# A change to a kernel

A Trainium2 kernel in raw Bass. Each change is traced through the code before it is run; then its result is given, and at the end why.

## The inputs

From the reference program:

~~~python
kernel_name = 'mk_vit_tower_d1_tok_img1024_r4_7b8331'
~~~

The reference program's inputs, by name, type and shape:

~~~text
x: float32 [8, 512, 256, 4]
L0_tok_weight: float32 [256, 4]
L0_tok_weighted_sum: float32 [256, 256]
L0_attn_qkv_w: float32 [768, 256]
L0_attn_qkv_b: float32 [768]
L0_attn_out_w: float32 [256, 256]
L0_attn_out_b: float32 [256]
L0_ffn_Wg: float32 [256, 8]
L0_ffn_bg: float32 [8]
L0_ffn_W1: float32 [8, 256, 1024]
L0_ffn_b1: float32 [8, 1024]
L0_ffn_W2: float32 [8, 1024, 256]
L0_ffn_b2: float32 [8, 256]
~~~

## The kernel

This version passes the check below. Parts that the changes do not touch are left out, as marked.

~~~python
from contextlib import ExitStack
import concourse.bass as bass
from concourse import mybir
F32 = mybir.dt.float32
F32R = mybir.dt.float32r
F16 = mybir.dt.float16
I32 = mybir.dt.int32
ALU = mybir.AluOpType
ACT = mybir.ActivationFunctionType
AX = mybir.AxisListType
P = 128
BATCHES = 8
TOKENS = 512
TT = TOKENS // P
D = 256
DK = D // P
TAPS = 4
XK = D * TAPS // P
HEADS = 16
HD = D // HEADS
GROUPS = HEADS // 4
QKV = 3 * D
EXPERTS = 8
HIDDEN = 1024
# ... lines 25 to 31 stand in the diff
SCORE_SCALE = HD ** -0.5
ONE_BITS = 127 << 23
EXPONENT = 0x7F800000
RSQRT_GUESS = 0x5F3759DF
TOP = 2.0 ** 14
FLOOR = 2.0 ** -40
def attention_order():
# ... lines 39 to 48 stand in the diff
        steps.append((first + PACE * (2 * u + 3) + 0.1, "weigh", u))
    for g in range(GROUPS):
        steps += [(first + PACE * (8 * (g + 1) + 1) + 0.15, "out_copy", g),
                  (first + PACE * (8 * (g + 1) + 3) + 0.2, "out_turn", g)]
# ... lines 53 to 59 stand in the diff
    return steps
PACE = 0.67
MIX = [1.2, 2.7, 4.2, 5.7]
PIECES = 4
def bodies():
    attention = attention_order()
# ... lines 66 to 78 stand in the diff
                while waiting:
                    order.append(waiting.pop(0)[1:])
                if hand and c == CHUNKS:
                    order.append(("hand_x", 0))
            if c >= LAG:
                order.append(("f2", c - LAG))
                if (c - LAG) % HM == HM - 1:
# ... lines 86 to 101 stand in the diff
        self.sem, self.per_batch = sem, per_batch
    def at(self, batch, count):
        return batch * self.per_batch + count
def wait(eng, signal, batch, count):
    value = signal.at(batch, count)
    if not (isinstance(value, int) and value <= 0):
        eng.wait_ge(signal.sem, value)
class Chain:
    def __init__(self, sem):
        self.sem, self.per_batch, self.count = sem, None, 0
# ... lines 112 to 115 left out
    def link(self, eng, ins):
        ins.then_inc(self.sem, 1)
        self.count += 1
        base = 0 if self.per_batch is None else self.batch * self.per_batch
        eng.wait_ge(self.sem, base + self.count)
def build(nc, x_t, mix_w, mix_sum_t, qkv_w_t, qkv_b, out_w_t, out_b, gate_w, gate_b, w1, b1_t, w2, b2,
# ... lines 122 to 125 left out
    with ExitStack() as ctx:
        def sb(name, shape, dt=F32):
            return ctx.enter_context(nc.sbuf_tensor(name, shape, dt))
        def bank(name):
            return ctx.enter_context(nc.psum_tensor(name, [P, 512], F32))
        def sem(name):
            return ctx.enter_context(nc.semaphore(name))
        def signal(name, per_batch):
            return Signal(sem(name), per_batch)
        ident = sb("ident", [P, P])
# ... lines 136 to 138 left out
        outw = sb("outw", [P, 2, DK, D], F32R)
        qkvb = sb("qkvb", [P, QKV])
        outb = sb("outb", [P, D])
        gatew = sb("gatew", [P, DK, EXPERTS])
        gateb = sb("gateb", [P, EXPERTS])
        b2sb = sb("b2sb", [EXPERTS, D])
        b1raw = sb("b1raw", [P, EXPERTS, HM])
# ... lines 146 to 148 left out
        unscale = sb("unscale", [P, EXPERTS])
        raw = sb("raw", [P, 4096])
        w1s = [sb(f"w1s{i}", [P, 2, DK, HIDDEN], F16) for i in range(2)]
        w2s = [sb(f"w2s{i}", [P, 2, HM, D], F16) for i in range(2)]
# ... lines 153 to 160 stand in the diff
        stack = sb("stack", [P, 2, HEADS, 4, HD], F16)
        qt = sb("qt", [P, HEADS // 2, TOKENS], F16)
        kt = sb("kt", [P, HEADS // 2, TOKENS], F16)
        v1 = sb("v1", [P, TT, HEADS, 2, HD])
# ... lines 165 to 170 stand in the diff
        mean = sb("mean", [P, TT])
        var = sb("var", [P, TT])
        gap = sb("gap", [P, TT])
        ss = sb("ss", [P, TT, 2 * HEADS])
        y1 = sb("y1", [P, TT * 2 * HEADS])
# ... lines 176 to 187 stand in the diff
        gw = sb("gw", [P, TT, EXPERTS])
        gs = sb("gs", [P, TT])
        accn = sb("accn", [P, TT, D])
# ... lines 191 to 194 left out
        mx = sb("mx", [P, 3])
# ... lines 196 to 200 left out
        bank_s = [bank(f"bank_s{i}") for i in range(2)]
        bank_m = bank("bank_m")
        bank_o = bank("bank_o")
# ... lines 204 to 209 stand in the diff
        proj_in = sem("proj_in")
# ... lines 211 to 217 stand in the diff
        scale_v = Chain(sem("scale_v"))
        parts_hi = sem("parts_hi")
        parts_lo = sem("parts_lo")
# ... lines 221 to 229 left out
        ln1_turned = signal("ln1_turned", TT)
        ln1_hi = signal("ln1_hi", TT)
        ln1_lo = signal("ln1_lo", TT)
# ... lines 233 to 242 stand in the diff
        exped = signal("exped", 4 * UNITS)
        weighed = signal("weighed", UNITS)
        o_out = signal("o_out", GROUPS)
        o_turned = signal("o_turned", GROUPS)
        att_out = signal("att_out", GROUPS)
        att_turned = signal("att_turned", TT)
        att_hi = signal("att_hi", TT)
        att_lo = signal("att_lo", TT)
        projected = signal("projected", TT)
        h2_out = signal("h2_out", TT)
        ln2_out = signal("ln2_out", TT)
        ln2_turned = signal("ln2_turned", TT)
        ln2_wide = signal("ln2_wide", 2 * TT)
        ln2_lo = signal("ln2_lo", TT)
        gated = signal("gated", TT)
        logit = signal("logit", 1)
# ... lines 259 to 261 left out
        gt_out = signal("gt_out", 1)
        b2_done = signal("b2_done", 2)
        att_v = Chain(sem("att_v"))
        accn_ready = signal("accn_ready", 2)
# ... lines 266 to 271 left out
        gate_unscaled = signal("gate_unscaled", EXPERTS)
        acc_done = signal("acc_done", EXPERTS * TT)
        stored = signal("stored", 16)
# ... lines 275 to 280 stand in the diff
            cut = slice(1024 * quarter, 1024 * (quarter + 1))
            return (w[:, part].rearrange("p k n -> p (k n)")[:, cut],
                    raw[:, 2048 * half:2048 * (half + 1)][:, cut], scl[:, half:half + 1])
# ... lines 284 to 302 left out
        def _(sp):
            def load_x(b, tiles):
                for t in tiles:
                    wait(sp, x_lo, b, 2 * (t - 1))
                    wait(sp, x_hi, b, 2 * (t - 1))
                    sp.dma_start(xraw[t % 2][:], x_t[b * TT + t]).then_inc(x_in[t % 2].sem, 16)
            sp.dma_start(sums, mix_sum_t.rearrange("(k p) o -> p k o", p=P)).then_inc(mix_in, 16)
            sp.dma_start(taps, mix_w.partition_broadcast(P)).then_inc(mix_in, 16)
# ... lines 311 to 316 left out
            for dst, src in ((ident, unit), (qkvb, qkv_b.partition_broadcast(P)), (cos, rope_cos), (sin, rope_sin),
                             (outb, out_b.partition_broadcast(P)), (gatew, gate_w.rearrange("(k p) e -> p k e", p=P)),
                             (gateb, gate_b.partition_broadcast(P)), (b1raw, b1_t), (b2sb, b2)):
                sp.dma_start(dst[:], src).then_inc(consts_in, 16)
# ... lines 321 to 333 stand in the diff
                sp.dma_start(w1_parts[e], w1s[e % 2][:]).then_inc(parts_out[e % 2], 16)
                sp.dma_start(w2_parts[e], w2s[e % 2][:]).then_inc(parts_out[e % 2], 16)
            def load_expert(b, e):
                s = e % 2
                wait(sp, z_ready, b, HM * (e - 1))
                sp.dma_start(w1s[s][:], w1_parts[e]).then_inc(w1_in[s].sem, 16)
                wait(sp, f2_done, b, HM * (e - 1))
                sp.dma_start(w2s[s][:], w2_parts[e]).then_inc(w2_in[s].sem, 16)
            def store(b):
                wait(sp, acc_done, b, EXPERTS * TT)
                sp.dma_start(out[b].rearrange("(t p) d -> p t d", p=P), acc[:]).then_inc(stored.sem, 16)
# ... lines 345 to 376 left out
            sp.wait_ge(stored.sem, 16 * BATCHES)
        @block.gpsimd
        def _(pool):
            def steps(stage, n, fb, ab):
                if stage == "f1":
                    wait(pool, h_hi, fb, 2 * (n + 1))
# ... lines 383 to 392 stand in the diff
                    pool.tensor_tensor(resid[:], resid[:], outb[:].unsqueeze(1).broadcast_to([P, TT, D]),
                                       ALU.add).then_inc(resid_biased.sem, 1)
            pool.memset(v1[:, :, :, 1, :], 1.0).then_inc(pool_consts, 1)
            pool.wait_ge(consts_in, 16 * 9)
            pool.tensor_copy(ident16[:], ident[:]).then_inc(pool_consts, 1)
            run(pool, steps)
        @block.scalar
        def _(act):
            def copy(out_ap, in_ap):
                return act.activation(out_ap, in_ap, ACT.Copy)
            for i in range(2):
                act.wait_ge(mix_made, i + 1)
                copy(flat_mix[0][:, half_mix[i]], made[:, half_mix[i]]).then_inc(set_hi, 1)
            def split_x(b, t):
                wait(act, x_in[t % 2], b, 16 * (t // 2 + 1))
                for half in range(2):
                    wait(act, x_used, b, 2 * (t - 1) + half + 1)
                    copy(xh[:, half_x[half]], xraw[t % 2][:, half_x[half]]).then_inc(x_hi.sem, 1)
            def steps(stage, n, fb, ab):
                if stage == "split":
                    split_x(ab, n)
                elif stage == "projections":
                    act.wait_ge(proj_in, 32)
                    copy(qkvw[:, 0].rearrange("p k n -> p (k n)"), raw_qkv).then_inc(set_hi, 1)
# ... lines 417 to 435 stand in the diff
                        wait(act, weighed, ab, u - 1)
                    for j in range(2):
                        wait(act, scored, ab, 2 * n + j + 1)
                        act.activation(probs[u % 2][:, 2 * half + j, :], score_bank(2 * n + j, fb is None)[:, :], ACT.Exp,
                                       scale=SCORE_SCALE).then_inc(exped.sem, 1)
                elif stage == "out_copy":
                    wait(act, weighed, ab, 4 * (n + 1))
                    wait(act, o_turned, ab, n)
# ... lines 444 to 465 stand in the diff
                    wait(act, h_lo, fb, n - 1)
                    act.activation(h32[n % 2][:], bank_h[n % 2][:, :], ACT.Relu,
                                   bias=b1s[:, e, m:m + 1]).then_inc(h_hi.sem, 1)
                    wait(act, f2_done, fb, n - HBUFS + 1)
                    act.activation(hh[n % HBUFS][:], bank_h[n % 2][:, :], ACT.Relu,
                                   bias=b1s[:, e, m:m + 1]).then_inc(h_hi.sem, 1)
                elif stage == "parts":
                    e, p = divmod(n, PIECES)
                    act.wait_ge(scales, e + 1)
                    if e >= 2 and p == 0:
                        act.wait_ge(parts_out[e % 2], 32 * (e // 2))
                        wait(act, z_ready, 0, HM * (e - 1))
                    if e >= 2 and p == PIECES // 2:
                        wait(act, f2_done, 0, HM * (e - 1))
                    high, cut, scale = piece(n, 0)
                    act.activation(high, cut, ACT.Copy, scale=scale).then_inc(parts_hi, 1)
            run(act, steps)
        @block.tensor
        def _(pe):
            def parts(out_ap, high, low, w, lo_w, start=True, stop=True):
                n = len(high)
                for k in range(n):
                    pe.matmul(out_ap, high[k], w[k], start=start and k == 0, stop=False, skip_group_check=True)
                    pe.matmul(out_ap, high[k], lo_w[k], start=False, stop=False, skip_group_check=True)
# ... lines 490 to 498 stand in the diff
                    wait(pe, mixed_out, ab, 2 * (n - 1))
                    if n == 0 and fb is None:
                        pe.wait_ge(set_lo, 2)
                    if n < 2:
                        wait(pe, accn_ready, ab, 0)
                    for half in range(2):
# ... lines 505 to 507 left out
                        last = parts(bank_s[n % 2][:, 0:D], [xh[:, k, :] for k in ks], [xl[:, k, :] for k in ks],
                                     [mix[:, 0, k, :] for k in ks], [mix[:, 1, k, :] for k in ks],
                                     start=half == 0, stop=half == 1)
# ... lines 511 to 522 stand in the diff
                    wait(pe, mixed_out, ab, 2 * TT)
# ... lines 524 to 550 stand in the diff
                        wait(pe, qt_out, ab, TT)
                        wait(pe, kt_out, ab, TT)
                    for j in range(2):
                        h = 4 * g + 2 * half + j
                        lo = 64 * j
                        wait(pe, exped, ab, 2 * n + j - (3 if fb is None else 1))
                        pe.matmul(score_bank(2 * n + j, fb is None)[:, :], kt[lo:lo + 64, h // 2, tile * P:(tile + 1) * P],
                                  qt[lo:lo + 64, h // 2, :], start=True, stop=True).then_inc(scored.sem, 1)
                elif stage == "weigh":
                    g, tile = divmod(n, TT)
# ... lines 561 to 567 stand in the diff
                        h = 4 * g + j
                        last = pe.matmul(bank_o[32 * j:32 * j + 32, :],
                                         v1[:, tile, h, :, :].rearrange("p s d -> p (s d)"),
                                         probs[n % 2][:, j, :], start=(tile == 0), stop=(tile == TT - 1),
                                         skip_group_check=True)
                    last.then_inc(weighed.sem, 1)
                elif stage == "out_turn":
                    wait(pe, o_out, ab, n + 1)
                    wait(pe, att_out, ab, n)
                    wait(pe, ln1_lo, ab, TT)
                    for t in range(TT):
                        last = pe.transpose(turn_ps[:, t, :], osb[:, t * P:(t + 1) * P], ident[:])
# ... lines 580 to 607 stand in the diff
                    wait(pe, gweight, ab, 1)
                    wait(pe, ln2_wide, ab, 2 * TT)
                    for t in range(TT):
                        last = pe.transpose(bank_m[0:EXPERTS, t * P:(t + 1) * P], wg[:, t, :], ident[:])
                    last.then_inc(gturned.sem, 1)
                elif stage == "bias2":
                    wait(pe, gt_out, ab, 1)
                    wait(pe, h2_out, ab, TT)
                    for t in range(TT):
                        last = pe.matmul(bank_s[t // 2][:, t % 2 * D:(t % 2 + 1) * D], wt[:, t * P:(t + 1) * P],
# ... lines 618 to 620 left out
                elif stage == "f1":
# ... lines 622 to 630 left out
                    for k in range(DK):
                        for wp, xp in ((0, 0), (0, 1), (1, 0)):
                            last = pe.matmul(bank_h[n % 2][:, :], w[:, wp, k, m * P:(m + 1) * P], x16[:, xp, k, :],
# ... lines 634 to 636 left out
                elif stage == "f2":
# ... lines 638 to 644 left out
                    for t in range(TT):
# ... lines 646 to 648 left out
                        high, low = hh[n % HBUFS][:, t * P:(t + 1) * P], hl[n % HBUFS][:, t * P:(t + 1) * P]
# ... lines 650 to 652 left out
                        last = pe.matmul(o, low, w[:, 0, m, :], start=False, stop=(m == HM - 1),
# ... lines 654 to 657 left out
        def _(dve):
            dve.wait_ge(mix_in, 32)
            rows = made.rearrange("p (k o) -> p k o", o=D)
            for i in range(2):
                for k in range(XK // 2 * i, XK // 2 * (i + 1)):
                    ins = dve.tensor_tensor(rows[:, k, :], sums[:, k % DK, :], taps[:, k // DK, :], ALU.mult)
                ins.then_inc(mix_made, 1)
            for i in range(2):
                dve.wait_ge(set_hi, i + 1)
                dve.tensor_tensor(flat_mix[1][:, half_mix[i]], made[:, half_mix[i]],
                                  flat_mix[0][:, half_mix[i]].bitcast(F32), ALU.subtract).then_inc(set_lo, 1)
            def rsqrt(v, n):
                a, b, c = y1[:, 0:n], y2[:, 0:n], y3[:, 0:n]
                att_v.link(dve, dve.tensor_scalar(b.bitcast(I32), v.bitcast(I32), 1, None,
# ... lines 672 to 678 stand in the diff
            def norm_scale(b):
                dve.tensor_tensor(gap[:], stats[:, :, 0, 1], stats[:, :, 1, 1], ALU.subtract)
                dve.tensor_tensor(mean[:], stats[:, :, 0, 1], stats[:, :, 1, 1], ALU.add)
                att_v.link(dve, dve.tensor_tensor(var[:], stats[:, :, 0, 2], stats[:, :, 1, 2], ALU.add))
# ... lines 683 to 687 left out
            def steps(stage, n, fb, ab):
# ... lines 689 to 697 left out
                elif stage == "projections":
                    for w, cut in ((qkvw, raw_qkv), (outw, raw_out)):
                        high, low = (w[:, part].rearrange("p k n -> p (k n)") for part in range(2))
                        dve.wait_ge(set_hi, 3 if w is qkvw else 4)
                        dve.tensor_tensor(low, cut, high.bitcast(F32), ALU.subtract).then_inc(set_lo, 1)
                elif stage == "mix":
                    wait(dve, x_used, ab, 2 * (n + 1))
                    dve.tensor_copy(resid[:, n, :], bank_s[n % 2][:, 0:D]).then_inc(mixed_out.sem, 1)
                    dve.bn_stats(stats[:, n].rearrange("p h s -> p (h s)"), bank_s[n % 2][:, 0:D])\
                       .then_inc(mixed_out.sem, 1)
                elif stage == "ln1":
# ... lines 709 to 712 left out
                    wait(dve, ln2_turned, ab, 0)
                    for t in range(TT):
                        dve.tensor_scalar(normed[:, t, :], resid[:, t, :], mean[:, t:t + 1], y1[:, t:t + 1],
# ... lines 716 to 723 stand in the diff
                    if n == 0:
                        wait(dve, weighed, ab, 0)
                    att_v.link(dve, dve.tensor_tensor(qk[:, n, :], bank_s[0][:, :], qkvb[:, 0:2 * D], ALU.add))
                    dve.tensor_tensor(v1[:, n, :, 0, :], bank_s[1][:, 0:D].rearrange("p (h d) -> p h d", d=HD),
                                      qkvb[:, 2 * D:QKV].rearrange("p (h d) -> p h d", d=HD), ALU.add)\
# ... lines 729 to 739 stand in the diff
                    sines = sin[:, n, :].rearrange("p (f two) -> p f two", two=2)
                    for side in range(2):
# ... lines 742 to 776 stand in the diff
                    att_v.link(dve, dve.reciprocal(rc[:], rows[:, :, :, HD]))
                    if n == 0:
                        wait(dve, att_turned, ab, 0)
                    dve.tensor_tensor(att[:, :, n * 4 * HD:(n + 1) * 4 * HD].rearrange("p t (j d) -> p t j d", d=HD),
                                      rows[:, :, :, 0:HD], rc[:].unsqueeze(3).broadcast_to([P, TT, 4, HD]),
# ... lines 782 to 789 stand in the diff
                    wait(dve, resid_biased, ab, 1)
                    wait(dve, handed_acc, ab, 0)
                    ins = dve.tensor_tensor(accn[:, n, :], bank_s[n % 2][:, 0:D], resid[:, n, :], ALU.add)
                    ins.then_inc(h2_out.sem, 1)
                    wait(dve, h2_out, ab, n + 1)
                    att_v.link(dve, dve.bn_stats(stats[:, n].rearrange("p h s -> p (h s)"), accn[:, n, :]))
                elif stage == "ln2":
                    norm_scale(ab)
                    wait(dve, ln1_turned, ab, TT)
                    for t in range(TT):
                        dve.tensor_scalar(normed[:, t, :], accn[:, t, :], mean[:, t:t + 1], y1[:, t:t + 1],
                                          ALU.subtract, ALU.mult).then_inc(ln2_out.sem, 1)
# ... lines 802 to 812 stand in the diff
                    att_v.link(dve, dve.tensor_scalar(pg[:], eg[:], 1.0, None, ALU.add))
                    att_v.link(dve, dve.reciprocal(pg[:], pg[:]))
                    wait(dve, gturned, ab, 0)
                    flat = [z[:].rearrange("p t e -> p (t e)") for z in (wg, lg, pg)]
# ... lines 817 to 819 left out
                    dve.tensor_copy(gwn[:], wg[:]).then_inc(accn_ready.sem, 1)
                elif stage == "bias2":
                    wait(dve, b2_done, ab, 2)
                    for s in range(2):
                        cut = accn[:, 2 * s:2 * s + 2, :].rearrange("p t d -> p (t d)")
                        ins = dve.tensor_tensor(cut, bank_s[s][:, :], cut, ALU.add)
                    ins.then_inc(accn_ready.sem, 1)
                elif stage == "hand_x":
                    if fb is not None:
                        wait(dve, z_ready, fb, CHUNKS)
# ... lines 830 to 839 stand in the diff
                    wait(dve, f2_done, fb, HM * (n + 1))
                    wait(dve, handed_acc, fb, 2)
                    wait(dve, acc_done, fb, TT * n)
                    dve.tensor_scalar(gs[:], gw[:, :, n], unscale[:, n:n + 1], None, ALU.mult)\
                       .then_inc(gate_unscaled.sem, 1)
                    wait(dve, gate_unscaled, fb, n + 1)
                    for t in range(TT):
                        dve.scalar_tensor_tensor(acc[:, t, :], bank_f[t // 2][:, t % 2 * D:(t % 2 + 1) * D],
# ... lines 848 to 859 stand in the diff
                    dve.wait_ge(parts_hi, n + 1)
                    high, _, _ = piece(n, 0)
                    low, cut, scale = piece(n, 1)
                    dve.scalar_tensor_tensor(low, cut, scale, high, ALU.mult, ALU.subtract).then_inc(parts_lo, 1)
            def make_scales(e):
                link = scale_v.link
                dve.wait_ge(maxima_all, e + 1)
# ... lines 867 to 890 left out
def kernel(**inputs):
# ... lines 892 to 918 left out
    for name, a in laid.items():
        a = _np.ascontiguousarray(a)
        arrays[f"in_{name}_dram"] = a
        args.append(nc.dram_tensor(f"in_{name}_dram", a.shape, _mybir.dt.from_np(a.dtype), kind="ExternalInput").ap())
    for n, (shape, dtype) in enumerate(_OUTS):
        dt = _mybir.dt.from_np(_np.dtype(dtype))
        args.append(nc.dram_tensor(f"out_{n}_dram", shape, dt, kind="ExternalOutput").ap())
# ... lines 926 to 929 left out
~~~

## The check

Each version is built for the chip and then run in the instruction-level simulator with its race detector on. The run must end, and the outputs must be finite and agree with the reference within bounds. A version can fail by a data race, a semaphore race, a deadlock, NaN or inf, wrong values, a read of memory that it has not written, or a refusal by the build. The simulator fills memory that was never written with NaN and refuses most reads of bytes that still belong to an earlier tile.

## Change 1, to the kernel above

~~~diff
--- before.py
+++ after.py
@@ -25,7 +25,7 @@
 HM = HIDDEN // P
 CHUNKS = EXPERTS * HM
 LAG = 2
-HBUFS = 4
+HBUFS = 3
 UNITS = GROUPS * TT
 LN_EPS = 1e-5
 NORM_EPS = 1e-12
@@ -39,10 +39,10 @@
     steps = []
     for t in range(TT):
         steps += [(MIX[max(t - 2, 0)] + 0.4 if t > 1 else 0.3 * (t + 1), "split", t), (MIX[t], "mix", t),
-                  (8 + 1.5 * t, "ln1_turn", t), (9 + 1.5 * t, "qkv", t), (9.6 + 1.5 * t, "rotate", t),
-                  (17 + 1.5 * t, "stack", t), (18.5 + 1.5 * t, "qk_turn", t)]
+                  (8 + 1.5 * t, "ln1_turn", t), (9.55 + 1.5 * t, "qkv", t), (9.6 + 1.5 * t, "rotate", t),
+                  (16.2 + 1.5 * t, "unit", t), (17.6 + 1.5 * t, "stack", t), (19 + 1.5 * t, "qk_turn", t)]
     steps += [(6.2, "ln1", 0), (15, "qk_norm", 0)]
-    first = 24.2
+    first = 24.6
     for n in range(2 * UNITS):
         steps.append((first + PACE * n, "scores", n))
     for u in range(UNITS):
@@ -53,7 +53,7 @@
     tail = first + PACE * (2 * UNITS + 4) + 1
     for t in range(TT):
         steps += [(tail + t, "att_turn", t), (tail + t + 1.1, "project", t), (tail + 7.6 + 0.8 * t, "ln2_turn", t),
-                  (tail + 8.3 + 0.8 * t, "logits", t)]
+                  (tail + 8.5 + 0.8 * t, "logits", t)]
     steps += [(tail + 5.2, "ln2", 0), (tail + 11.2, "gates", 0), (tail + 12.7, "gates_turn", 0),
               (tail + 13.7, "bias2", 0)]
     steps.sort(key=lambda s: s[0])
@@ -66,13 +66,15 @@
     prep = [(0.4 + 0.9 * p, "parts", PIECES + p) for p in range(PIECES)]
     for e in range(2, EXPERTS):
         start = HM * (e - 1)
-        prep += [(start + 0.3, "maxima", e), (start + 1.4, "scales", e)]
+        prep += [(start - 1.3, "maxima", 2 * e), (start + 0.3, "maxima", 2 * e + 1), (start + 0.9, "scales", e)]
         prep += [(start + at, "parts", PIECES * e + p) for p, at in enumerate((2.3, 3.1, 3.9, 4.7))]
     def merge(waiting, hand):
         waiting, order = sorted(waiting, key=lambda s: s[0]), []
         for c in range(CHUNKS + LAG):
             if c < CHUNKS:
                 order.append(("f1", c))
+                if c == HM // 2:
+                    order.append(("hand_acc", 0))
                 while waiting and waiting[0][0] < c + 0.5:
                     order.append(waiting.pop(0)[1:])
             else:
@@ -86,16 +88,16 @@
                     order.append(("acc", (c - LAG) // HM))
             while waiting and waiting[0][0] < c + 1:
                 order.append(waiting.pop(0)[1:])
-        return order + [("hand_acc", 0)] * hand
+        return order
     between = {("split", 2): [("projections", 0)],
-               ("scores", 3): [("maxima", 0), ("scales", 0)],
+               ("scores", 3): [("maxima", 0), ("maxima", 1), ("scales", 0)],
                ("scores", 7): [("parts", 0)], ("scores", 11): [("parts", 1)],
                ("scores", 15): [("parts", 2)], ("scores", 19): [("parts", 3)],
-               ("scores", 31): [("maxima", 1), ("scales", 1)]}
+               ("scores", 31): [("maxima", 2), ("maxima", 3), ("scales", 1)]}
     first = []
     for step in attention:
         first += [step[1:]] + between.get(step[1:], [])
-    first += [("hand_x", 0), ("hand_acc", 0)]
+    first.append(("hand_x", 0))
     return first, merge(attention + prep, True), merge(attention, True), merge([], False)
 class Signal:
     def __init__(self, sem, per_batch):
@@ -153,8 +155,8 @@
         xraw = [sb(f"xraw{i}", [P, XK, P]) for i in range(2)]
         resid = sb("resid", [P, TT, D])
         normed = sb("normed", [P, TT, D])
-        turned_h = sb("turned_h", [P, DK, P], F32R)
-        turned_l = sb("turned_l", [P, DK, P], F32R)
+        turned_h = sb("turned_h", [P, 2, DK, P], F32R)
+        turned_l = sb("turned_l", [P, 2, DK, P], F32R)
         qk = sb("qk", [P, TT, 2 * D])
         tmp_a = sb("tmp_a", [P, 2 * D])
         tmp_b = sb("tmp_b", [P, 2 * D])
@@ -165,6 +167,7 @@
         probs = [sb(f"probs{i}", [P, 4, TOKENS]) for i in range(2)]
         xh = sb("xh", [P, XK, P], F32R)
         xl = sb("xl", [P, XK, P], F32R)
+        squares = probs[0][:, 0, :]
         osb = tmp_b
         att = normed
         stats = sb("stats", [P, TT, 2, 3])
@@ -176,12 +179,12 @@
         y2 = sb("y2", [P, TT * 2 * HEADS])
         y3 = sb("y3", [P, TT * 2 * HEADS])
         rc = sb("rc", [P, TT, 4])
-        wide = sb("wide", [P, DK, P])
+        wide = sb("wide", [P, 2, DK, P])
         lg = sb("lg", [P, TT, EXPERTS])
         eg = sb("eg", [P, TT, EXPERTS])
         pg = sb("pg", [P, TT, EXPERTS])
         wg = sb("wg", [P, TT, EXPERTS])
-        wt = sb("wt", [EXPERTS, TOKENS])
+        wt = tmp_a[0:EXPERTS, :]
         x16n = sb("x16n", [P, 2, DK, TOKENS], F16)
         x16 = sb("x16", [P, 2, DK, TOKENS], F16)
         gwn = sb("gwn", [P, TT, EXPERTS])
@@ -204,6 +207,7 @@
         bank_h = [bank(f"bank_h{i}") for i in range(2)]
         bank_f = [bank(f"bank_f{i}") for i in range(2)]
         turn_ps = bank_m[:, :].rearrange("p (k t) -> p k t", t=P)
+        tile_ps = [b[:, 0:DK * P].rearrange("p (k t) -> p k t", t=P) for b in (bank_m, bank_o)]
         consts_in = sem("consts_in")
         pool_consts = sem("pool_consts")
         mix_in = sem("mix_in")
@@ -211,7 +215,7 @@
         mix_made = sem("mix_made")
         set_hi = sem("set_hi")
         set_lo = sem("set_lo")
-        raw_in = sem("raw_in")
+        raw_in = [sem(f"raw_in{i}") for i in range(2)]
         maxima = sem("maxima")
         maxima_all = sem("maxima_all")
         scales = sem("scales")
@@ -233,10 +237,12 @@
         resid_biased = signal("resid_biased", 1)
         qkv_done = signal("qkv_done", TT)
         qkv_out = signal("qkv_out", 2 * TT)
+        squared = signal("squared", TT)
+        summed = signal("summed", TT)
         qk_unit = signal("qk_unit", TT)
-        stack_hi = signal("stack_hi", TT)
+        stack_hi = signal("stack_hi", 2 * TT)
         stack_ready = signal("stack_ready", 2 * TT)
-        stack_turned = signal("stack_turned", TT)
+        stack_turned = signal("stack_turned", 2 * TT)
         qt_out = signal("qt_out", TT)
         kt_out = signal("kt_out", TT)
         scored = signal("scored", 4 * UNITS)
@@ -275,6 +281,11 @@
         block = ctx.enter_context(nc.Block())
         def score_bank(n, alone):
             return ([bank_s[0], bank_s[1], bank_h[0], bank_h[1]] if alone else bank_s)[n % (4 if alone else 2)]
+        def stack_slots(t, a):
+            high, low = ((stack[:, 0, :, 0:4:2, :], stack[:, 0, :, 1:4:2, :]) if a == 0 else
+                         (stack[:, 1, :, 0:2, :], stack[:, 1, :, 2:4, :]))
+            values = (tmp_a, tmp_b)[t % 2][:, a * D:(a + 1) * D].rearrange("p (h d) -> p h d", d=HD)
+            return high, low, values.unsqueeze(2).broadcast_to([P, HEADS, 2, HD])
         def piece(p, part):
             half, quarter = divmod(p % PIECES, PIECES // 2)
             w = (w2s if half else w1s)[p // PIECES % 2]
@@ -321,13 +332,15 @@
             load_x(0, [2, 3])
             def load_raw(e):
                 if e:
-                    sp.wait_ge(parts_lo, PIECES * e)
+                    sp.wait_ge(parts_lo, PIECES * (e - 1) + PIECES // 2)
                 else:
                     sp.wait_ge(set_lo, 4)
                 sp.dma_start(raw[:, 0:2048].rearrange("p (k n) -> p k n", k=DK),
-                             w1[e].rearrange("(k p) n -> p k n", p=P)).then_inc(raw_in, 16)
+                             w1[e].rearrange("(k p) n -> p k n", p=P)).then_inc(raw_in[0], 16)
+                if e:
+                    sp.wait_ge(parts_lo, PIECES * e)
                 sp.dma_start(raw[:, 2048:4096].rearrange("p (k n) -> p k n", k=HM),
-                             w2[e].rearrange("(k p) n -> p k n", p=P)).then_inc(raw_in, 16)
+                             w2[e].rearrange("(k p) n -> p k n", p=P)).then_inc(raw_in[1], 16)
             def store_parts(e):
                 sp.wait_ge(parts_hi, PIECES * (e + 1))
                 sp.wait_ge(parts_lo, PIECES * (e + 1))
@@ -383,10 +396,11 @@
                     wait(pool, f2_done, fb, n - HBUFS + 1)
                     pool.tensor_tensor(hl[n % HBUFS][:], h32[n % 2][:], hh[n % HBUFS][:], ALU.subtract)\
                         .then_inc(h_lo.sem, 1)
-                elif stage == "maxima":
-                    pool.wait_ge(maxima, 3 * (n + 1))
-                    if n:
-                        pool.wait_ge(scales, n)
+                elif stage == "maxima" and n % 2:
+                    e = n // 2
+                    pool.wait_ge(maxima, 3 * (e + 1))
+                    if e:
+                        pool.wait_ge(scales, e)
                     pool.partition_all_reduce(mxr[:], mx[:], P, bass.bass_isa.ReduceOp.max).then_inc(maxima_all, 1)
                 elif stage == "qkv" and n == TT - 1:
                     wait(pool, ln1_out, ab, TT)
@@ -417,19 +431,28 @@
                     copy(outw[:, 0].rearrange("p k n -> p (k n)"), raw_out).then_inc(set_hi, 1)
                 elif stage == "ln1_turn":
                     wait(act, ln1_turned, ab, n + 1)
-                    wait(act, qkv_done, ab, n)
+                    if n >= 2:
+                        wait(act, qkv_done, ab, n - 1)
                     wait(act, projected, ab, 0)
-                    copy(turned_h[:], turn_ps[:, 0:DK, :]).then_inc(ln1_hi.sem, 1)
+                    copy(turned_h[:, n % 2], tile_ps[n % 2]).then_inc(ln1_hi.sem, 1)
+                elif stage == "rotate":
+                    wait(act, qkv_out, ab, 2 * (n + 1))
+                    wait(act, summed, ab, n)
+                    wait(act, weighed, ab, 0)
+                    act.activation(squares, qk[:, n, :], ACT.Square).then_inc(squared.sem, 1)
                 elif stage == "stack":
                     wait(act, qk_unit, ab, n + 1)
-                    wait(act, stack_turned, ab, n)
-                    copy(stack[:, :, :, 0, :], tmp_a[:].rearrange("p (a h d) -> p a h d", a=2, d=HD))\
-                        .then_inc(stack_hi.sem, 1)
+                    for a in range(2):
+                        wait(act, stack_turned, ab, 2 * (n - 1) + a + 1)
+                        high, _, unit_qk = stack_slots(n, a)
+                        copy(high, unit_qk).then_inc(stack_hi.sem, 1)
                 elif stage == "qk_turn":
-                    wait(act, stack_turned, ab, n + 1)
-                    wait(act, scored, ab, 0)
-                    copy(qt[:, :, n * P:(n + 1) * P],
-                         bank_s[0][:, :].bitcast(F16).rearrange("p (h t) -> p h t", t=P)).then_inc(qt_out.sem, 1)
+                    for a, (dst, done) in enumerate(((qt, qt_out), (kt, kt_out))):
+                        wait(act, stack_turned, ab, 2 * n + a + 1)
+                        if a == 0:
+                            wait(act, scored, ab, 0)
+                        copy(dst[:, :, n * P:(n + 1) * P],
+                             bank_s[a][:, :].bitcast(F16).rearrange("p (h t) -> p h t", t=P)).then_inc(done.sem, 1)
                 elif stage == "scores":
                     u, half = divmod(n, 2)
                     if half == 0:
@@ -444,22 +467,24 @@
                     copy(osb[:], bank_o[:, :]).then_inc(o_out.sem, 1)
                 elif stage == "att_turn":
                     wait(act, att_turned, ab, n + 1)
-                    wait(act, projected, ab, n)
+                    if n >= 2:
+                        wait(act, projected, ab, n - 1)
                     wait(act, qkv_done, ab, TT)
-                    copy(turned_h[:], turn_ps[:, 0:DK, :]).then_inc(att_hi.sem, 1)
+                    copy(turned_h[:, n % 2], tile_ps[n % 2]).then_inc(att_hi.sem, 1)
                 elif stage == "ln2_turn":
                     wait(act, ln2_turned, ab, n + 1)
-                    wait(act, gated, ab, n)
-                    wait(act, ln2_lo, ab, n)
-                    copy(wide[:], turn_ps[:, 0:DK, :]).then_inc(ln2_wide.sem, 1)
+                    if n >= 2:
+                        wait(act, gated, ab, n - 1)
+                        wait(act, ln2_lo, ab, n - 1)
+                    copy(wide[:, n % 2], tile_ps[n % 2]).then_inc(ln2_wide.sem, 1)
                     wait(act, handed_x, ab, 0)
-                    copy(x16n[:, 0, :, n * P:(n + 1) * P], turn_ps[:, 0:DK, :]).then_inc(ln2_wide.sem, 1)
+                    copy(x16n[:, 0, :, n * P:(n + 1) * P], tile_ps[n % 2]).then_inc(ln2_wide.sem, 1)
                 elif stage == "gates":
                     wait(act, logit, ab, 1)
                     act.activation(eg[:], lg[:], ACT.Exp, scale=-1.0).then_inc(gexp.sem, 1)
                 elif stage == "gates_turn":
                     wait(act, gturned, ab, 1)
-                    copy(wt[:, :], bank_m[0:EXPERTS, :]).then_inc(gt_out.sem, 1)
+                    copy(wt, bank_m[0:EXPERTS, :]).then_inc(gt_out.sem, 1)
                 elif stage == "f1":
                     e, m = divmod(n, HM)
                     wait(act, z_ready, fb, n + 1)
@@ -490,9 +515,9 @@
                     last = pe.matmul(out_ap, low[k], w[k], start=False, stop=stop and k == n - 1,
                                      skip_group_check=True)
                 return last
-            def turn(signal_, source):
+            def turn(signal_, t, source):
                 for k in range(DK):
-                    last = pe.transpose(turn_ps[:, k, :], source(k), ident[:])
+                    last = pe.transpose(tile_ps[t % 2][:, k, :], source(k), ident[:])
                 last.then_inc(signal_.sem, 1)
             def steps(stage, n, fb, ab):
                 if stage == "mix":
@@ -511,12 +536,15 @@
                         last.then_inc(x_used.sem, 1)
                 elif stage == "ln1_turn":
                     wait(pe, ln1_out, ab, n + 1)
-                    wait(pe, ln1_lo, ab, n)
-                    if n == 0:
+                    if n >= 2:
+                        wait(pe, ln1_lo, ab, n - 1)
+                    elif n == 1:
+                        wait(pe, ln2_wide, ab, 0)
+                    else:
                         wait(pe, gt_out, ab, 0)
                     if n == 0 and fb is None:
                         pe.wait_ge(consts_in, 16 * 9)
-                    turn(ln1_turned, lambda k: normed[:, n, k * P:(k + 1) * P])
+                    turn(ln1_turned, n, lambda k: normed[:, n, k * P:(k + 1) * P])
                 elif stage == "qkv":
                     wait(pe, ln1_hi, ab, n + 1)
                     wait(pe, ln1_lo, ab, n + 1)
@@ -524,27 +552,26 @@
                     wait(pe, qkv_out, ab, 2 * n)
                     if n == 0 and fb is None:
                         pe.wait_ge(set_lo, 4)
-                    high = [turned_h[:, k, :] for k in range(DK)]
-                    low = [turned_l[:, k, :] for k in range(DK)]
+                    high = [turned_h[:, n % 2, k, :] for k in range(DK)]
+                    low = [turned_l[:, n % 2, k, :] for k in range(DK)]
                     parts(bank_s[0][:, :], high, low, [qkvw[:, 0, k, 0:2 * D] for k in range(DK)],
                           [qkvw[:, 1, k, 0:2 * D] for k in range(DK)])
                     last = parts(bank_s[1][:, 0:D], high, low, [qkvw[:, 0, k, 2 * D:QKV] for k in range(DK)],
                                  [qkvw[:, 1, k, 2 * D:QKV] for k in range(DK)])
                     last.then_inc(qkv_done.sem, 1)
                 elif stage == "qk_turn":
-                    wait(pe, stack_ready, ab, 2 * (n + 1))
                     wait(pe, qkv_out, ab, 2 * TT)
-                    wait(pe, qt_out, ab, n)
-                    wait(pe, kt_out, ab, n)
                     if n == 0 and fb is None:
                         pe.wait_ge(pool_consts, 2)
                     for a in range(2):
+                        wait(pe, stack_ready, ab, 2 * n + a + 1)
+                        wait(pe, (qt_out, kt_out)[a], ab, n)
                         turned = bank_s[a][:, :].bitcast(F16).rearrange("p (h t) -> p h t", t=P)
                         for h in range(HEADS // 2):
                             last = pe.transpose(turned[:, h, :],
                                                 stack[:, a, 2 * h:2 * h + 2, :, :].rearrange("p h s d -> p (h s d)"),
                                                 ident16[:])
-                    last.then_inc(stack_turned.sem, 1)
+                        last.then_inc(stack_turned.sem, 1)
                 elif stage == "scores":
                     (g, tile), half = divmod(n // 2, TT), n % 2
                     if n == 0:
@@ -561,7 +588,7 @@
                     wait(pe, exped, ab, 4 * (n + 1))
                     if n == 0:
                         wait(pe, qkv_out, ab, 2 * TT)
-                        wait(pe, logit, ab, 0)
+                        wait(pe, ln1_lo, ab, TT)
                     if tile == 0:
                         wait(pe, o_out, ab, g)
                     for j in range(4):
@@ -580,28 +607,32 @@
                     last.then_inc(o_turned.sem, 1)
                 elif stage == "att_turn":
                     wait(pe, att_out, ab, GROUPS)
-                    wait(pe, att_lo, ab, n)
-                    turn(att_turned, lambda k: att[:, n, k * P:(k + 1) * P])
+                    if n >= 2:
+                        wait(pe, att_lo, ab, n - 1)
+                    elif n == 1:
+                        wait(pe, o_out, ab, GROUPS)
+                    turn(att_turned, n, lambda k: att[:, n, k * P:(k + 1) * P])
                 elif stage == "project":
                     wait(pe, att_hi, ab, n + 1)
                     wait(pe, att_lo, ab, n + 1)
                     wait(pe, exped, ab, 4 * UNITS)
                     wait(pe, h2_out, ab, n - 1)
-                    last = parts(bank_s[n % 2][:, 0:D], [turned_h[:, k, :] for k in range(DK)],
-                                 [turned_l[:, k, :] for k in range(DK)], [outw[:, 0, k, :] for k in range(DK)],
+                    last = parts(bank_s[n % 2][:, 0:D], [turned_h[:, n % 2, k, :] for k in range(DK)],
+                                 [turned_l[:, n % 2, k, :] for k in range(DK)], [outw[:, 0, k, :] for k in range(DK)],
                                  [outw[:, 1, k, :] for k in range(DK)])
                     last.then_inc(projected.sem, 1)
                 elif stage == "ln2_turn":
                     wait(pe, ln2_out, ab, n + 1)
                     wait(pe, att_lo, ab, TT)
-                    wait(pe, ln2_wide, ab, 2 * n)
-                    turn(ln2_turned, lambda k: normed[:, n, k * P:(k + 1) * P])
+                    if n >= 2:
+                        wait(pe, ln2_wide, ab, 2 * (n - 1))
+                    turn(ln2_turned, n, lambda k: normed[:, n, k * P:(k + 1) * P])
                 elif stage == "logits":
                     wait(pe, ln2_wide, ab, 2 * n + 1)
                     if n == 0:
-                        wait(pe, o_out, ab, GROUPS)
+                        wait(pe, h2_out, ab, TT)
                     for k in range(DK):
-                        last = pe.matmul(bank_o[:, n * EXPERTS:(n + 1) * EXPERTS], wide[:, k, :], gatew[:, k, :],
+                        last = pe.matmul(bank_s[0][:, n * EXPERTS:(n + 1) * EXPERTS], wide[:, n % 2, k, :], gatew[:, k, :],
                                          start=(k == 0), stop=(k == DK - 1), skip_group_check=True)
                     last.then_inc(gated.sem, 1)
                 elif stage == "gates_turn":
@@ -672,7 +703,7 @@
                                                   ALU.logical_shift_right))
                 att_v.link(dve, dve.tensor_scalar(a.bitcast(I32), b.bitcast(I32), -1.0, float(RSQRT_GUESS),
                                                   ALU.mult, ALU.add))
-                for _ in range(4):
+                for _ in range(3):
                     att_v.link(dve, dve.scalar_tensor_tensor(b, a, -0.5, a, ALU.mult, ALU.mult))
                     att_v.link(dve, dve.tensor_tensor(c, b, v, ALU.mult))
                     att_v.link(dve, dve.scalar_tensor_tensor(a, c, 1.5, a, ALU.add, ALU.mult))
@@ -716,8 +747,10 @@
                                           ALU.subtract, ALU.mult).then_inc(ln1_out.sem, 1)
                 elif stage == "ln1_turn":
                     wait(dve, ln1_hi, ab, n + 1)
-                    wait(dve, qkv_done, ab, n)
-                    dve.tensor_tensor(turned_l[:], turn_ps[:, 0:DK, :], turned_h[:].bitcast(F32), ALU.subtract)\
+                    if n >= 2:
+                        wait(dve, qkv_done, ab, n - 1)
+                    dve.tensor_tensor(turned_l[:, n % 2], tile_ps[n % 2], turned_h[:, n % 2].bitcast(F32),
+                                      ALU.subtract)\
                        .then_inc(ln1_lo.sem, 1)
                 elif stage == "qkv":
                     wait(dve, qkv_done, ab, n + 1)
@@ -729,11 +762,10 @@
                        .then_inc(qkv_out.sem, 2)
                 elif stage == "rotate":
                     row = qk[:, n, :]
-                    att_v.link(dve, dve.tensor_tensor(tmp_a[:], row, row, ALU.mult))
-                    att_v.link(dve, dve.tensor_reduce(ss[:, n, :], tmp_a[:].rearrange("p (h d) -> p h d", d=HD),
-                                                      AX.X, ALU.add))
                     heads = row.rearrange("p (h d) -> p h d", d=HD)
                     c = cos[:, n, :].unsqueeze(1).broadcast_to([P, 2 * HEADS, HD])
+                    if n == 0:
+                        wait(dve, b2_done, ab, 0)
                     dve.tensor_tensor(tmp_a[:].rearrange("p (h d) -> p h d", d=HD), heads, c, ALU.mult)
                     pairs = row.rearrange("p (h f two) -> p h f two", f=HD // 2, two=2)
                     swapped = tmp_b[:].rearrange("p (h f two) -> p h f two", f=HD // 2, two=2)
@@ -742,35 +774,28 @@
                         s = sines[:, :, side].unsqueeze(1).broadcast_to([P, 2 * HEADS, HD // 2])
                         ins = dve.tensor_tensor(swapped[:, :, :, side], pairs[:, :, :, 1 - side], s, ALU.mult)
                     att_v.link(dve, ins)
-                    att_v.link(dve, dve.tensor_tensor(row, tmp_a[:], tmp_b[:], ALU.add))
+                    wait(dve, squared, ab, n + 1)
+                    dve.tensor_tensor(row, tmp_a[:], tmp_b[:], ALU.add)
+                    dve.tensor_reduce(ss[:, n, :], squares.rearrange("p (h d) -> p h d", d=HD), AX.X, ALU.add)\
+                       .then_inc(summed.sem, 1)
                 elif stage == "qk_norm":
+                    wait(dve, summed, ab, TT)
                     flat = ss[:].rearrange("p t h -> p (t h)")
                     att_v.link(dve, dve.tensor_scalar(flat, flat, NORM_EPS * NORM_EPS, None, ALU.max))
                     rsqrt(flat, TT * 2 * HEADS)
-                elif stage == "stack":
-                    wait(dve, stack_hi, ab, n)
+                elif stage == "unit":
                     scale = y1[:, n * 2 * HEADS:(n + 1) * 2 * HEADS].unsqueeze(2)\
                         .broadcast_to([P, 2 * HEADS, HD])
-                    dve.tensor_tensor(tmp_a[:].rearrange("p (h d) -> p h d", d=HD),
+                    dve.tensor_tensor((tmp_a, tmp_b)[n % 2][:].rearrange("p (h d) -> p h d", d=HD),
                                       qk[:, n, :].rearrange("p (h d) -> p h d", d=HD), scale, ALU.mult)\
                        .then_inc(qk_unit.sem, 1)
-                    wait(dve, stack_hi, ab, n + 1)
-                    wait(dve, stack_turned, ab, n)
-                    both = tmp_a[:].rearrange("p (a h d) -> p a h d", a=2, d=HD)
+                elif stage == "stack":
                     wait(dve, qk_unit, ab, n + 1)
-                    dve.tensor_tensor(stack[:, 0, :, 1, :], both[:, 0], stack[:, 0, :, 0, :], ALU.subtract)
-                    att_v.link(dve, dve.tensor_tensor(stack[:, 1, :, 2, :], both[:, 1], stack[:, 1, :, 0, :],
-                                                      ALU.subtract))
-                    dve.tensor_copy(stack[:, 0, :, 2:4, :], stack[:, 0, :, 0:2, :]).then_inc(stack_ready.sem, 1)
-                    for s in (0, 2):
-                        ins = dve.tensor_copy(stack[:, 1, :, s + 1, :], stack[:, 1, :, s, :])
-                    ins.then_inc(stack_ready.sem, 1)
-                elif stage == "qk_turn":
-                    wait(dve, stack_turned, ab, n + 1)
-                    wait(dve, scored, ab, 0)
-                    dve.tensor_copy(kt[:, :, n * P:(n + 1) * P],
-                                    bank_s[1][:, :].bitcast(F16).rearrange("p (h t) -> p h t", t=P))\
-                       .then_inc(kt_out.sem, 1)
+                    for a in range(2):
+                        high, low, unit_qk = stack_slots(n, a)
+                        wait(dve, stack_hi, ab, 2 * n + a + 1)
+                        wait(dve, stack_turned, ab, 2 * (n - 1) + a + 1)
+                        dve.tensor_tensor(low, unit_qk, high, ALU.subtract).then_inc(stack_ready.sem, 1)
                 elif stage == "out_turn":
                     wait(dve, o_turned, ab, n + 1)
                     rows = bank_m[:, :].rearrange("p (t j d) -> p t j d", t=TT, j=4)
@@ -782,8 +807,10 @@
                                       ALU.mult).then_inc(att_out.sem, 1)
                 elif stage == "att_turn":
                     wait(dve, att_hi, ab, n + 1)
-                    wait(dve, projected, ab, n)
-                    dve.tensor_tensor(turned_l[:], turn_ps[:, 0:DK, :], turned_h[:].bitcast(F32), ALU.subtract)\
+                    if n >= 2:
+                        wait(dve, projected, ab, n - 1)
+                    dve.tensor_tensor(turned_l[:, n % 2], tile_ps[n % 2], turned_h[:, n % 2].bitcast(F32),
+                                      ALU.subtract)\
                        .then_inc(att_lo.sem, 1)
                 elif stage == "project":
                     wait(dve, projected, ab, n + 1)
@@ -802,11 +829,11 @@
                 elif stage == "ln2_turn":
                     wait(dve, ln2_wide, ab, 2 * (n + 1))
                     cut = slice(n * P, (n + 1) * P)
-                    dve.tensor_tensor(x16n[:, 1, :, cut], wide[:], x16n[:, 0, :, cut], ALU.subtract)\
+                    dve.tensor_tensor(x16n[:, 1, :, cut], wide[:, n % 2], x16n[:, 0, :, cut], ALU.subtract)\
                        .then_inc(ln2_lo.sem, 1)
                 elif stage == "gates":
                     wait(dve, gated, ab, TT)
-                    dve.tensor_tensor(lg[:], bank_o[:, 0:TT * EXPERTS].rearrange("p (t e) -> p t e", t=TT),
+                    dve.tensor_tensor(lg[:], bank_s[0][:, 0:TT * EXPERTS].rearrange("p (t e) -> p t e", t=TT),
                                       gateb[:].unsqueeze(1).broadcast_to([P, TT, EXPERTS]), ALU.add)\
                        .then_inc(logit.sem, 1)
                     wait(dve, gexp, ab, 1)
@@ -830,10 +857,9 @@
                     wait(dve, ln2_lo, ab, TT)
                     dve.tensor_copy(x16[:], x16n[:]).then_inc(handed_x.sem, 1)
                 elif stage == "hand_acc":
-                    if fb is not None:
-                        wait(dve, stored, fb, 16)
-                        wait(dve, acc_done, fb, EXPERTS * TT)
-                    wait(dve, accn_ready, ab, 2)
+                    wait(dve, stored, fb, 0)
+                    wait(dve, acc_done, fb, 0)
+                    wait(dve, accn_ready, fb, 2)
                     dve.tensor_copy(gw[:], gwn[:]).then_inc(handed_acc.sem, 1)
                     dve.tensor_copy(acc[:], accn[:]).then_inc(handed_acc.sem, 1)
                 elif stage == "acc":
@@ -848,12 +874,15 @@
                                                  gs[:, t:t + 1], acc[:, t, :], ALU.mult, ALU.add)\
                            .then_inc(acc_done.sem, 1)
                 elif stage == "maxima":
-                    dve.wait_ge(raw_in, 32 * (n + 1))
-                    if n:
-                        dve.wait_ge(maxima_all, n)
-                    for k, values in enumerate((raw[:, 0:2048], raw[:, 2048:4096], b1raw[:, n, :])):
-                        dve.tensor_reduce(mx[:, k:k + 1], values, AX.X, ALU.max, apply_absolute_value=True)\
+                    e, second = divmod(n, 2)
+                    dve.wait_ge(raw_in[second], 16 * (e + 1))
+                    if e:
+                        dve.wait_ge(maxima_all, e)
+                    if not second:
+                        dve.tensor_reduce(mx[:, 2:3], b1raw[:, e, :], AX.X, ALU.max, apply_absolute_value=True)\
                            .then_inc(maxima, 1)
+                    dve.tensor_reduce(mx[:, second:second + 1], raw[:, 2048 * second:2048 * (second + 1)], AX.X,
+                                      ALU.max, apply_absolute_value=True).then_inc(maxima, 1)
                 elif stage == "scales":
                     make_scales(n)
                 elif stage == "parts":
~~~

### Trace

1. Hunks in order.
- HBUFS goes 4→3 (hh, hl rings).
- Schedule: a new "unit" stage, shifted times, `first` 24.6, logits at +8.5.
- maxima is split in two per expert, and scales moves earlier. hand_acc moves from the end of a body to c == 4.
- turned_h, turned_l and wide get two slots. `squares` aliases probs[0], `wt` aliases tmp_a, and `tile_ps` alternates bank_m and bank_o.
- raw_in becomes two semaphores. squared and summed are new, and stack_hi and stack_turned count 2*TT.
- `stack_slots` is new, load_raw waits per half, and Pool maxima runs on odd n.
- ACT takes the squares, the duplicated high copies and the kt copies. The PE waits follow.
- Logits go to bank_s[0]. Newton steps go 4→3. DVE rotate, unit, stack, hand_acc and maxima are rewritten.

2. Ring of three. ACT waits `f2_done, fb, n - HBUFS + 1`. For n=3 this is 1, so chunk 0, the prior user of slot 0, is consumed. PE emits f2(0) at c=2, before f1(3), so no cycle forms. For n=63 it waits 61, which covers chunk 60. Across batches, does 64 % 3 = 1 break the ring? Chunk 0 of batch b takes slot 0, last used by chunk 63, yet the wait is only 64b-2. However ACT first waits `z_ready, fb, 1`, raised by PE's f1(0), which is issued after f2(63) because the merge drains LAG chunks. The Trainium skill's TensorE page says matmuls start and complete in program order. Pool waits h_hi behind that ACT work. The wrap is closed by z_ready, not by the f2_done wait.

3. tile_ps. PE ln1_turn 2 writes bank_m after ln1_lo 1, and turn 3 writes bank_o after ln1_lo 2. Turn 1 in a later batch waits ln2_wide of all earlier batches, and turn 0 waits gt_out. weigh(0) takes bank_o after ln1_lo TT; out_turn takes bank_m after the same. att_turn 0 follows att_out GROUPS and att_turn 1 follows o_out GROUPS. ln2_turn starts after att_lo TT, and tiles 2 and 3 wait ln2_wide 2 and 4. Each PSUM bank has its readers ordered before the next writer.

4. Two-slot operands. ACT's third turned_h write waits qkv_done 1; the att form waits projected 1. The first two writes wait projected(ab,0) or qkv_done TT. wide tile 2 waits gated 1 and ln2_lo 1. The first two wide tiles of a later batch are behind ln2_turned, which PE raises after the earlier logits and after DVE's ln2_out, itself after its earlier ln2_lo reads. That closes.

5. Logits in bank_s[0], columns 0..31. PE waits h2_out TT, so DVE has read all projections. bias2 waits gt_out, which follows gturned, gweight and the DVE read into lg. Each `start` clears bits, not finished data.

6. squares. ACT waits qkv_out 2(n+1), raised after the qk add; summed n, so the prior reduce is done; and weighed(ab,0), so PE has left probs[0]. DVE waits squared n+1 before overwriting row and before reducing. qk_norm waits summed 4. Could Exp overwrite squares early? Exp waits scored, behind kt_out, stack_turned, stack_ready and qk_norm; no.

7. tmp_a and tmp_b. The unlinked row add is followed by the reduce and then by qkv's link, which waits on a later DVE completion. That orders the next rotate write. For n=3, summed TT serves. Unit 2 rewrites tmp_a after stack 1, where DVE waited stack_turned 1 and 2; those follow stack_ready 1 and 2, and so tile 0's ACT and DVE reads. osb is written after weighed. wt is written after gturned, and the next batch's rotate waits `b2_done, ab, 0`. wt is [8,512], the width bias2 uses.

8. Stack layout and counts. q formerly held h,l,h,l: now high takes slots 0,2 and low 1,3. k formerly held h,h,l,l: high 0:2, low 2:4. Broadcast shape is [128,16,2,16] on both sides. For n=0, a=0 the wait is 8b-1, exactly the turn of tile 3's q half; a=1 gives 8b. PE waits stack_ready 1,2 then 3,4, and 7,8 at the end. ACT raises qt_out and kt_out once per tile, and PE waits each at n. The scored(ab,0) wait for qt also precedes the kt copy.

9. Order of the list. qk_turn(n-1) is at 17.5+1.5n and stack(n) at 17.6+1.5n. project(n-2) is at tail+n-0.9 before att_turn(n). logits(n-2) is at tail+6.9+0.8n before ln2_turn(n) at 7.6+0.8n. qkv(0) at 9.55 precedes rotate(0) at 9.6. These waits point backwards or form a forward chain inside one stage.

10. Raw weights. load_raw(1) waits parts_lo 2, then 4; pieces 0,1 read the first half and 2,3 the second. Low pieces follow parts_hi, so ACT's reads are done. DVE waits 16(e+1) on each semaphore, and no later load of that half starts before the wait has passed. Maxima increments are 2 then 1, giving Pool's 3(e+1). mx is rewritten only after maxima_all e. maxima(4) at 6.7 follows expert 1's parts at 0.4..3.1; maxima(6) at 14.7 follows expert 2's at up to 12.7. The SP main sequence is left out, but the old form needed the same final parts_lo count before either load.

11. hand_acc at c=4 copies accn for fb; the first acc(0) comes at c=9. It waits stored(fb,0), acc_done(fb,0) and accn_ready(fb,2). project of ab=fb+1, far later, waits handed_acc(ab,0), equal to 2·ab. The old end-of-body wait on stored already needed the store issued by then. The last body also emits hand_acc, so every batch gets two increments.

12. Newton: a relative error near 0.034 falls to about 1.8e-3, 5e-6, then fp32 rounding, so three steps suffice. Every body with attention steps loses the same number of links, keeping the Chain count uniform.

13. Legality and space. The subtractions have one PSUM input each, ACT reads PSUM as F16, and Pool gets no PSUM operand. Per partition, turned_h, turned_l and wide add 3 KiB, while wt and two ring buffers free 4 KiB.

14. No fault survives. The riskiest access is ACT's hh[0] write at a batch's first chunk, closed by `wait(act, z_ready, fb, n + 1)` behind PE's f2(63). The forecast is that the check passes, with residual doubt in the unprinted SP order.

Verdict before the run: it passes the check (chance of passing: 85 in 100).

### Result

The version passed the check.

## Why change 1 passed

A near version failed with a data race:

~~~text
PsumBankConflict: PSUM bank conflict (core 0): Activation READ(bank_m) and the earlier PE WRITE(bank_m) both use PSUM bank 2, partitions 0-31, and nothing orders them: the earlier instruction is PE instruction #100 and engine Activation is only synchronized with PE instructions through #98.
Prior Instruction I-3572 :  PE Matmult out=[dt.float32@bank_m_set+384:[[512, 128], [1, 128]]] in=[dt.float32@ident_set:[[128, 128], [1, 128]], dt.float32@normed_set+384:[[1024, 128], [1, 128]]] start_tensor_calc=True stop_tensor_calc=True is_transpose=True tile_size=(128, 128) tile_position=(0, 0)  update:S[ln1_turned]++1
[cut]
~~~

From that version to this one (the hunks that bear on the fault; 7 others are left out):

~~~diff
--- before.py
+++ after.py
@@ -208,5 +208,5 @@
         bank_f = [bank(f"bank_f{i}") for i in range(2)]
         turn_ps = bank_m[:, :].rearrange("p (k t) -> p k t", t=P)
-        tile_ps = bank_m[:, :].rearrange("p (i k t) -> p i k t", i=2, t=P)
+        tile_ps = [b[:, 0:DK * P].rearrange("p (k t) -> p k t", t=P) for b in (bank_m, bank_o)]
         consts_in = sem("consts_in")
         pool_consts = sem("pool_consts")
@@ -435,5 +435,5 @@
                         wait(act, qkv_done, ab, n - 1)
                     wait(act, projected, ab, 0)
-                    copy(turned_h[:, n % 2], tile_ps[:, n % 2]).then_inc(ln1_hi.sem, 1)
+                    copy(turned_h[:, n % 2], tile_ps[n % 2]).then_inc(ln1_hi.sem, 1)
                 elif stage == "rotate":
                     wait(act, qkv_out, ab, 2 * (n + 1))
@@ -518,5 +518,5 @@
             def turn(signal_, t, source):
                 for k in range(DK):
-                    last = pe.transpose(tile_ps[:, t % 2, k, :], source(k), ident[:])
+                    last = pe.transpose(tile_ps[t % 2][:, k, :], source(k), ident[:])
                 last.then_inc(signal_.sem, 1)
             def steps(stage, n, fb, ab):
@@ -539,5 +539,7 @@
                     if n >= 2:
                         wait(pe, ln1_lo, ab, n - 1)
-                    if n == 0:
+                    elif n == 1:
+                        wait(pe, ln2_wide, ab, 0)
+                    else:
                         wait(pe, gt_out, ab, 0)
                     if n == 0 and fb is None:
@@ -587,5 +589,5 @@
                     if n == 0:
                         wait(pe, qkv_out, ab, 2 * TT)
-                        wait(pe, logit, ab, 0)
+                        wait(pe, ln1_lo, ab, TT)
                     if tile == 0:
                         wait(pe, o_out, ab, g)
~~~

The easiest place to break is the two-slot transpose. PE `ln1_turn` tile 1 has no wait on `ln1_hi` or `ln1_lo` of tile 0, so PE may write tile 1 while ACT and DVE still read tile 0. What makes that legal is `tile_ps = [b[:, 0:DK * P]... for b in (bank_m, bank_o)]`: the two tiles lie in different PSUM banks.

The near version put both slots in `bank_m`. Its message names a PE write at `bank_m_set+384` from `normed_set+384`, which is tile 1, k = 1, raising `ln1_turned`. ACT is synchronized only through PE #98, two instructions before #100. The unnamed ACT read is likely the tile 0 copy behind `wait(act, ln1_turned, ab, n + 1)`. The columns are disjoint, yet the bank and quadrant are shared. The message states that this is a conflict, and the Trainium skill's PSUM page gives the same rule.

Moving odd tiles to `bank_o` creates new neighbours. `wait(pe, ln1_lo, ab, TT)` keeps `weigh` off the bank until the last ln1 read is done. For tile 1, `wait(pe, ln2_wide, ab, 0)` clears the earlier batch's readers. Tiles 2 and 3 reuse a bank only after `ln1_lo` counts 1 and 2.

The trace in hindsight. The forecast was right. Step 3 decided it: it put alternate tiles in `bank_m` and `bank_o` and found the wait before each next writer that it named. It did not spell out that tile 1 is written with tile 0's readers unordered, which is the hazard that separate banks remove. The trace ranked the `hh[0]` wrap as riskiest; the near run broke at the transposes instead. One clause is false: step 13 gives the subtractions one PSUM input each, but those into `stack` and `x16n` read SBUF only; at most one is what legality needs, so the forecast stands. The ring bytes in step 13 rest on `hh` and `hl` declarations that are not printed, step 5 on the unprinted `gweight` increment, and step 10 on an unprinted SP order. The pass settles the doubt over SP order as far as the simulator goes. A chip run is not run.

To carry over. When a PSUM tile is double-buffered so that PE writes one slot while ACT or DVE reads the other, check that the slots lie in different banks (or at least different quadrants), then check each borrowed bank's other users for waits in both directions.
